# A change to a kernel

A Trainium2 kernel in raw Bass. Each change is traced through the code before it is run; then its result is given, and at the end why.

## The inputs

From the reference program:

~~~python
kernel_name = 'mk_hybrid_d1_jaxref_r4_de6e15'
~~~

The reference program's inputs, by name, type and shape:

~~~text
L0_attn_a_x: float32 [8, 512, 256]
L0_attn_a_ln1_g: float32 [256]
L0_attn_a_ln1_b: float32 [256]
L0_attn_a_ln2_g: float32 [256]
L0_attn_a_ln2_b: float32 [256]
L0_attn_a_rms_w: float32 [256]
L0_attn_a_in_proj_w: float32 [256, 512]
L0_attn_a_conv_w: float32 [256, 4]
L0_attn_a_conv_b: float32 [256]
L0_attn_a_x_proj_w: float32 [256, 96]
L0_attn_a_dt_proj_w: float32 [64, 256]
L0_attn_a_dt_proj_b: float32 [256]
L0_attn_a_A_log: float32 [256, 16]
L0_attn_a_D_param: float32 [256]
L0_attn_a_out_proj_w: float32 [256, 256]
L0_attn_a_ffn_w1: float32 [256, 1024]
L0_attn_a_ffn_b1: float32 [1024]
L0_attn_a_ffn_w2: float32 [1024, 256]
L0_attn_a_ffn_b2: float32 [256]
L0_attn_b_w_att_val: float32 [16, 16, 16]
L0_attn_b_wv_w: float32 [256, 256]
L0_attn_b_wv_b: float32 [256]
L0_attn_b_out_w: float32 [256, 256]
L0_attn_b_out_b: float32 [256]
L0_ffn_wf: float32 [256, 256]
L0_ffn_uf: float32 [256, 256]
L0_ffn_bf: float32 [256]
L0_ffn_wi: float32 [256, 256]
L0_ffn_ui: float32 [256, 256]
L0_ffn_bi: float32 [256]
L0_ffn_wc: float32 [256, 256]
L0_ffn_uc: float32 [256, 256]
L0_ffn_bc: float32 [256]
L0_ffn_wo: float32 [256, 256]
L0_ffn_uo: float32 [256, 256]
L0_ffn_bo: float32 [256]
L0_ffn_in_c: float32 [256]
~~~

## The kernel

This version passes the check below. Parts that the changes do not touch are left out, as marked.

~~~python
import numpy as np
import concourse.bass as bass
from concourse import mybir
from contextlib import ExitStack
F32 = mybir.dt.float32
BF16 = mybir.dt.bfloat16
ALU = mybir.AluOpType
ACT = mybir.ActivationFunctionType
AXIS = mybir.AxisListType
P = 128
D = 256
NB, L = 8, 512
NT = L // P
NF = D // P
NS = 16
SG = 4
EB = P // SG
NJ = D // EB
TAPS = 4
# ... lines 20 to 25 left out
EPS = 1e-5
# ... lines 27 to 38 left out
NU = 2 * NB
NSC = HU * NT
class Count:
    def __init__(self, sem):
        self.sem, self.n = sem, 0
    def up(self, ins, by=1):
        ins.then_inc(self.sem, by)
        self.n += by
def first_uses():
# ... lines 48 to 52 left out
    for i in range(-2, NB + 2):
        mid, front, back, gate = (0 <= i + d < NB for d in (1, 2, -1, -2))
        if mid:
            use("act", "xi", i + 1, 2)
        if back:
# ... lines 58 to 62 left out
        if mid:
            use("act", "z", i + 1, 2)
        if back:
            use("act", "bturn", i - 1, 2)
        if mid:
            use("act", "xp", i + 1, 1)
        if back:
            use("act", "ffn", i - 1, 4)
        if mid:
            use("act", "dt", i + 1, 2)
        if back:
# ... lines 74 to 76 left out
        if back:
            use("dve", "ffn_out", i - 1, 2)
        if gate:
            use("dve", "gf", i - 2, 2)
        if front:
            use("act", "fturn", i + 2, 2)
    return place, who
def second_uses():
# ... lines 85 to 88 left out
    for p in range(-4, NU):
        b, odd = p // 2, p % 2
        end, front, gate = 0 <= p - 1 < NU, odd and b + 2 < NB, 0 <= b - 1 < NB
# ... lines 92 to 96 left out
        if front:
# ... lines 98 to 101 left out
        if front:
            use(("q", b + 2, 0), "act")
            use(("q", b + 2, 1), "act")
        if odd and gate:
            for name in ("gc", "gf"):
# ... lines 107 to 127 left out
    use(("gf", last, 1), "act")
# ... lines 129 to 131 left out
def build(nc, t_in, out):
    ctx = ExitStack()
    with ctx:
        sem = lambda name: ctx.enter_context(nc.semaphore(name))
# ... lines 136 to 158 left out
        feat = lambda v: v.rearrange("p (f t) -> p f t", f=NF)
# ... lines 160 to 163 left out
        half_bias, in_c2, conv_half, A_neg = sb("half_bias", 4), sb("in_c2", NF), sb("conv_half", 10), sb("A_neg", NJ * SG)
        c_state = sb("c_state", NF, L)
# ... lines 166 to 169 left out
        f_stats, f_mv, f_neg, f_rs, f_nb = sb("f_stats", NT, 6), sb("f_mv", NT, 2), sb("f_neg", NT), sb("f_rs", 2, NT), sb("f_nb", 2, NT)
        f_sq = sb("f_sq", NT)
        bg_stats, bg_mv, bg_neg, bg_rs, bg_nb = ([sb(f"{n}{i}", *shape) for i in range(2)] for n, shape in (
            ("bg_stats", (NT, 6)), ("bg_mv", (NT, 2)), ("bg_neg", (NT,)), ("bg_rs", (NT,)), ("bg_nb", (NT,))))
        col = lambda name, i=0: vec[:, VEC[name][0] + i:VEC[name][0] + i + 1]
        row = lambda name: rows[:, ROWS.index(name), :]
        over_tiles = lambda r: r.unsqueeze(1).to_broadcast([P, NT, D])
# ... lines 177 to 181 left out
        K0, K1 = (sb1(f"back{i}", NT * D) for i in range(2))
# ... lines 183 to 188 left out
        x_front, xi_pad = sb1("x_front", NT, D), sb1("xi_pad", NF, TAPS - 1 + L)
        sz = [sb1(f"sz{i}", NF, L) for i in range(2)]
        dbc, dd_out = sb1("dbc", L), sb1("dd_out", NF, 2, L)
# ... lines 192 to 197 left out
        T0, T1 = (sb1(f"front{i}", NT * D) for i in range(2))
        mid0, mid1 = (sb1(f"middle{i}", NT * D) for i in range(2))
# ... lines 200 to 231 left out
        w_small, w_mamba, w_ffn, w_gate, w_att = (sem(f"w_{n}") for n in ("small", "mamba", "ffn", "gate", "att"))
        dve_own, act_own, pool_own = sem("dve_own"), sem("act_own"), sem("pool_own")
        set_bias, set_A, exp_A, set_pool, c_init = (sem(n) for n in ("set_bias", "set_A", "exp_A", "set_pool", "c_init"))
        x_in, xh_sent = [sem(f"x_in{i}") for i in range(2)], [sem(f"xh_sent{i}") for i in range(4)]
        x_back_in, xh_back_in = sem("x_back_in"), sem("xh_back_in")
        bc_sent, bc_in = [sem(f"bc_sent{i}") for i in range(2)], [sem(f"bc_in{i}") for i in range(2)]
        dd_sent, dd_in = sem("dd_sent"), [sem(f"dd_in{i}") for i in range(NSLOT)]
# ... lines 239 to 246 stand in the diff
        b_var, b_rstd, h2_ok, xs_ok, n_var, n_rstd, xr_ok, gth_ok, c_new = (sem(n) for n in (
            "b_var", "b_rstd", "h2_ok", "xs_ok", "n_var", "n_rstd", "xr_ok", "gth_ok", "c_new"))
        set_gate, cuo_pe, cuo_ok = sem("set_gate"), sem("cuo_pe"), sem("cuo_ok")
        c2_init, x2_in, xwo_in = sem("c2_init"), [sem(f"x2_in{i}") for i in range(2)], [sem(f"xwo_in{i}") for i in range(2)]
        xc2_ok, th2_ok, x2_ok, a_var, a_rstd, xa_ok, x2b_ok = (sem(n) for n in ("xc2_ok", "th2_ok", "x2_ok", "a_var", "a_rstd", "xa_ok", "x2b_ok"))
        m2_pe, m2_act, m2_dve, cast_ok, sub_ok, v_ok = (sem(n) for n in ("m2_pe", "m2_act", "m2_dve", "cast_ok", "sub_ok", "v_ok"))
# ... lines 253 to 261 left out
        ring = lambda *name: bank(5 + PLACE1[name] % 3)
        def ring_done(e, *name):
            e.wait_ge(r_pe, PLACE1[name] + 1)
# ... lines 265 to 284 left out
        def sp_first(e):
            x_tile = lambda b: t_in["x"][b].rearrange("(t p) d -> p t d", p=P)
            e.dma_start(vec, t_in["vec"]).then_inc(w_small, 16)
            e.dma_start(x_front, x_tile(0)).then_inc(x_in[0], 16)
# ... lines 289 to 302 left out
            def bc_load(b, q):
# ... lines 304 to 306 left out
                src = bc_dram[b % 2].rearrange("(c s q g) t -> s q c (g t)", c=2, s=SG, q=2)
                for c in range(2):
                    e.dma_start(bcb[q][:, c].rearrange("p g t -> p (g t)"),
                                src[:, q, c].unsqueeze(0).to_broadcast([EB, SG, 2 * L])).then_inc(bc_in[q], 16)
            def dd_load(b, j):
# ... lines 312 to 318 left out
                e.dma_start(ddb[n % NSLOT], dd_dram[b % 2][j * EB:(j + 1) * EB].unsqueeze(1)
                            .to_broadcast([EB, SG, 2, L])).then_inc(dd_in[n % NSLOT], 16)
            for i in range(-2, NB + 2):
                s, mid, front, back, gate = (0 <= i + d < NB for d in (0, 1, 2, -1, -2))
# ... lines 323 to 326 left out
                if back:
# ... lines 328 to 338 left out
                if mid:
# ... lines 340 to 351 left out
                if mid:
                    b = i + 1
                    e.wait_ge(du_ok, b + 1)
# ... lines 355 to 358 left out
                    e.dma_start(dd_dram[b % 2].rearrange("(f p) c t -> p f c t", p=P), dd_out).then_inc(dd_sent, 16)
                if front:
# ... lines 361 to 364 left out
                    e.dma_start(rows_of(xh_dram[b % 4]), x_front).then_inc(xh_sent[b % 4], 16)
                    if b + 1 < NB:
                        e.wait_ge(xh_sent[b % 4], 16 * (b // 4 + 1))
                        e.dma_start(x_front, x_tile(b + 1)).then_inc(x_in[(b + 1) % 2], 16)
                    if b == 0:
                        more_weights()
                if mid:
# ... lines 372 to 374 left out
                if back:
                    ring_out(e, "ffn_out", i - 1, 1)
                    e.dma_start(rows_of(x1_dram[i - 1]), x_back).then_inc(x1_sent[(i - 1) % 2], 16)
        def dve_first(e, own):
            e.wait_ge(w_small, 64)
            c0 = VEC["bf"][0]
            e.tensor_scalar(half_bias, vec[:, c0:c0 + 4], 0.5, None, ALU.mult).then_inc(set_bias, 1)
            c1 = VEC["conv_w"][0]
            own.up(e.tensor_scalar(conv_half, vec[:, c1:c1 + 10], 0.5, None, ALU.mult))
            c2 = VEC["in_c"][0]
            e.tensor_scalar(in_c2, vec[:, c2:c2 + NF], 2.0, None, ALU.mult).then_inc(set_bias, 1)
            e.wait_ge(exp_A, 1)
            e.tensor_scalar(A_neg, A_neg, -1.0, None, ALU.mult).then_inc(set_A, 1)
            def moments(src, st, m):
                for t in range(NT):
                    ins = e.bn_stats(st[:, t, :], src[:, t, :])
                own.up(ins)
# ... lines 392 to 426 stand in the diff
                e.wait_ge(conv_ok, 2 * b + 2)
                if b >= 2:
                    ring_done(e, "out", b - 2, 1)
                    e.wait_ge(du_ok, b - 1)
                e.scalar_tensor_tensor(xc[b % 2], dd_out[:, :, 0, :], 1.0, feat(mid0), ALU.add, ALU.mult).then_inc(xc_ok, 1)
            def mid_sz(b):
                e.wait_ge(tanh_ok, 2 * b + 2)
                e.scalar_tensor_tensor(sz[b % 2], dd_out[:, :, 1, :], 1.0, sz[b % 2], ALU.add, ALU.mult).then_inc(sz_ok, 1)
# ... lines 435 to 444 stand in the diff
                h, a = hb[n % NHB], dA[n % 2]
                to = h if u in POOL_HC else a
                e.wait_ge(bx_ok, n + 1)
                for g in range(2):
                    e.wait_ge(dA_ok, 2 * n + g + 1)
                    e.tensor_tensor_scan(to[:, g, :], a[:, g, :], h[:, g, :], 0.0, ALU.mult, ALU.add).then_inc(scan_ok, 1)
                if u not in POOL_HC:
                    e.wait_ge(scan_ok, 2 * n + 2)
                    e.tensor_tensor(h, a, bcb[q][:, 1, :, :], ALU.mult).then_inc(hc_dve, 1)
            def gated(b, f):
                x = xc[b % 2][:, f, :]
                e.wait_ge(sum_pe, 4 * b + 2 * f + 2)
                e.wait_ge(du_ok, b + 1)
                own.up(e.scalar_tensor_tensor(bank(4), x, col("D", f), bank(4), ALU.mult, ALU.add))
                e.wait_ge(own.sem, own.n)
                e.wait_ge(sz_ok, b + 1)
                e.tensor_tensor(x, bank(4), sz[b % 2][:, f, :], ALU.mult).then_inc(yT_ok, 1)
            def back_sum(b):
                e.wait_ge(xh_back_in, 16 * (b + 1))
                for u in range(2):
                    tiles = slice(2 * u, 2 * u + 2)
                    ring_done(e, "out", b, u)
                    e.tensor_tensor(xh_back[:, tiles, :], halves(ring("out", b, u)), xh_back[:, tiles, :], ALU.add).then_inc(r_dve, 1)
            def back_moments(b):
                ring_out(e, "out", b, 1)
                if b > 0:
                    e.wait_ge(h2_ok, b)
                norm_moments(xh_back, 0, b_var)
            def back_new(b):
                e.wait_ge(xs_ok, b + 1)
                for u in range(2):
                    tiles = slice(2 * u, 2 * u + 2)
                    ring_done(e, "ffn_out", b, u)
                    e.tensor_tensor(x_back[:, tiles, :], halves(ring("ffn_out", b, u)), x_back[:, tiles, :], ALU.add).then_inc(r_dve, 1)
# ... lines 479 to 482 left out
            def gate_in(b):
                ring_out(e, "gi", b, 1)
                for f in range(NF):
                    e.wait_ge(gth_ok, 4 * b + f + 1)
                    e.scalar_tensor_tensor(feat(X1)[:, f, :], feat(X1)[:, f, :], 1.0, ring("gc", b, f), ALU.add, ALU.mult).then_inc(r_dve, 1)
            def gate_state(b):
                if b == 0:
                    e.wait_ge(c_init, 1 + NF)
# ... lines 491 to 497 stand in the diff
            for i in range(-2, NB + 2):
                s, mid, front, back, gate = (0 <= i + d < NB for d in (0, 1, 2, -1, -2))
                for u in range(NUNIT):
                    if s:
# ... lines 502 to 513 stand in the diff
                        mid_sz(i + 1)
                    if u == 6 and front:
                        front_moments(i + 2)
                    if u == 10 and mid:
                        mid_soft(i + 1)
                    if u == 11 and s:
# ... lines 520 to 527 stand in the diff
                        gate_state(i - 2)
                if i == -1:
                    e.wait_ge(w_gate, 64)
                    e.tensor_scalar(uh, uh, 0.5, None, ALU.mult).then_inc(set_gate, 1)
                    e.tensor_scalar(uo, uo, 0.5, None, ALU.mult).then_inc(set_gate, 1)
        def act_first(e, own):
            e.wait_ge(w_small, 64)
            c2 = VEC["A_log"][0]
            e.activation(A_neg, vec[:, c2:c2 + NJ * SG], ACT.Exp).then_inc(exp_A, 1)
            e.wait_ge(set_A, 1)
            e.wait_ge(set_bias, 2)
            e.wait_ge(set_pool, 2)
            def front_apply(b):
                e.wait_ge(f_rstd, 2 * b + 1)
                if b > 0:
                    ring_done(e, "fturn", b - 1, 1)
# ... lines 544 to 549 stand in the diff
            def front_square(b):
                e.wait_ge(h_ok, b + 1)
                for t in range(NT):
                    ins = e.activation(tok(T1)[:, t, :], tok(T0)[:, t, :], ACT.Square, accum_out=f_sq[:, t:t + 1])
                ins.then_inc(sq_ok, 1)
            def front_rms(b):
                e.wait_ge(f_rstd, 2 * b + 2)
                e.wait_ge(xh_ok, b + 1)
                for t in range(NT):
                    ins = e.activation(tok(T0)[:, t, :], tok(T0)[:, t, :], ACT.Copy, scale=f_sq[:, t:t + 1])
                ins.then_inc(m_ok, 1)
            def front_turned(b):
                for f in range(NF):
                    ring_done(e, "fturn", b, f)
                    e.activation(feat(T1)[:, f, :], ring("fturn", b, f), ACT.Copy, scale=col("rms_w", f)).then_inc(r_act, 1)
            def mid_xi(b):
                for f in range(NF):
# ... lines 567 to 572 stand in the diff
                    ring_done(e, "z", b, f)
                    if b >= 2:
                        e.wait_ge(yT_ok, 2 * (b - 2) + 2)
                    e.activation(sz[b % 2][:, f, :], ring("z", b, f), ACT.Copy, scale=0.5).then_inc(r_act, 1)
            def mid_th(b):
                e.wait_ge(conv_ok, 2 * b + 2)
                if b > 0:
                    e.wait_ge(dd_sent, 16 * b)
                e.activation(dd_out[:, :, 0, :], feat(mid0), ACT.Tanh).then_inc(tanh_ok, 1)
            def mid_tz(b):
                ring_out(e, "z", b, 1)
                e.activation(dd_out[:, :, 1, :], sz[b % 2], ACT.Tanh).then_inc(tanh_ok, 1)
            def mid_dbc(b):
                ring_done(e, "xp", b, 0)
                if b > 0:
                    e.wait_ge(bc_sent[(b - 1) % 2], 16 * ((b - 1) // 2 + 1))
                e.activation(dbc[0:NR, :], ring("xp", b, 0)[0:NR, :], ACT.Copy).then_inc(r_act, 1)
            def mid_dt(b):
                for f in range(NF):
                    ring_done(e, "dt", b, f)
                    e.activation(feat(mid0)[:, f, :], ring("dt", b, f), ACT.Abs, bias=col("dt_b", f))
                    e.activation(feat(mid1)[:, f, :], ring("dt", b, f), ACT.Relu, bias=col("dt_b", f)).then_inc(r_act, 1)
            def mid_soft(b):
                ring_out(e, "dt", b, 1)
                own.up(e.activation(mid0, mid0, ACT.Exp, scale=-1.0))
                e.wait_ge(own.sem, own.n)
                e.wait_ge(sz_ok, b + 1)
                own.up(e.activation(dd_out[:, :, 1, :], feat(mid0), ACT.Identity, bias=1.0))
                e.wait_ge(own.sem, own.n)
                e.wait_ge(xc_ok, b + 1)
                e.activation(dd_out[:, :, 0, :], dd_out[:, :, 1, :], ACT.Ln).then_inc(soft_ok, 1)
            def decay(b, u):
# ... lines 605 to 612 left out
                for g in range(2):
                    a = (4 * f + jj) * SG + 2 * q + g
                    e.activation(dA[n % 2][:, g, :], ddb[k % NSLOT][:, 0, :], ACT.Exp, scale=A_neg[:, a:a + 1]).then_inc(dA_ok, 1)
            def apply(src, dst, which, done):
                for t in range(NT):
                    ins = e.activation(dst[:, t, :], src[:, t, :], ACT.Identity, scale=bg_rs[which][:, t:t + 1], bias=bg_nb[which][:, t:t + 1])
                ins.then_inc(done, 1)
            def back_apply(b):
                e.wait_ge(b_rstd, b + 1)
                if b > 0:
                    ring_done(e, "ffn_out", b - 1, 1)
                apply(xh_back, tok(K0), 0, h2_ok)
            def back_turned(b):
                for f in range(NF):
                    ring_done(e, "bturn", b, f)
                    e.activation(feat(K1)[:, f, :], ring("bturn", b, f), ACT.Identity, scale=col("ln2_g", f),
                                 bias=col("ln2_b", f)).then_inc(r_act, 1)
            def back_relu(b, c):
                name, k = ffn(c)
                ring_done(e, name, b, k)
                if c == 6 and b > 0:
                    e.wait_ge(xwo1_sent[(b - 1) % 2], 16 * ((b - 1) // 2 + 1))
                e.activation(relu[c], ring(name, b, k), ACT.Relu, bias=col("ffn_b1", c)).then_inc(r_act, 1)
# ... lines 636 to 638 left out
            def gate_turned(b):
                for f in range(NF):
                    ring_done(e, "gturn", b, f)
                    e.activation(feat(X0)[:, f, :], ring("gturn", b, f), ACT.Copy).then_inc(r_act, 1)
            def gate_xwo(b):
                for u in range(2):
                    ring_done(e, "xwo", b, u)
                    e.activation(tok(G2)[:, 2 * u:2 * u + 2, :], halves(ring("xwo", b, u)), ACT.Copy).then_inc(r_act, 1)
            def gate_i(b):
                for f in range(NF):
                    ring_done(e, "gi", b, f)
                    e.activation(feat(X1)[:, f, :], ring("gi", b, f), ACT.Tanh, bias=half_bias[:, 2 + f:3 + f], scale=0.5).then_inc(r_act, 1)
            def gate_c(b):
                for f in range(NF):
                    ring_done(e, "gc", b, f)
                    e.activation(ring("gc", b, f), ring("gc", b, f), ACT.Tanh, bias=col("bc", f), scale=1.0).then_inc(gth_ok, 1)
            def gate_f(b):
                for f in range(NF):
                    ring_done(e, "gf", b, f)
                    e.activation(ring("gf", b, f), ring("gf", b, f), ACT.Tanh, bias=half_bias[:, f:f + 1], scale=0.5).then_inc(gth_ok, 1)
            for i in range(-2, NB + 2):
                s, mid, front, back, gate = (0 <= i + d < NB for d in (0, 1, 2, -1, -2))
                if s:
                    decay(i, 0)
                for u in range(NUNIT):
                    if s and u + 1 < NUNIT:
                        decay(i, u + 1)
                    if u == 0 and gate:
                        gate_apply(i - 2)
                    if u == 0 and mid:
# ... lines 669 to 682 stand in the diff
                    if u == 6 and back:
                        back_turned(i - 1)
                    if u == 6 and mid:
                        mid_dbc(i + 1)
                    if u == 7 and back:
                        for c in range(4):
                            back_relu(i - 1, c)
                    if u == 8 and mid:
                        mid_dt(i + 1)
                    if u == 8 and back:
                        back_relu(i - 1, 4)
# ... lines 694 to 704 stand in the diff
                        front_square(i + 2)
                    if u == 13 and front:
                        front_rms(i + 2)
                    if u == 15 and gate:
                        gate_f(i - 2)
                    if u == 15 and front:
                        front_turned(i + 2)
        def pool_first(e, own):
            e.memset(neg_half, -0.5).then_inc(set_pool, 1)
            e.memset(xi_pad[:, :, 0:TAPS - 1], 0.0).then_inc(set_pool, 1)
            e.memset(c_state, 0.0).then_inc(c_init, 1)
            e.wait_ge(w_small, 64)
            e.wait_ge(set_bias, 2)
            e.wait_ge(set_pool, 1)
            for f in range(NF):
# ... lines 720 to 734 stand in the diff
            def front_scale(b):
                e.wait_ge(h_raw, b + 1)
# ... lines 737 to 746 stand in the diff
            def bx(b, u):
                f, q, jj = UNITS[u]
                n, k = NUNIT * b + u, NJ * b + 4 * f + jj
                e.wait_ge(dd_in[k % NSLOT], 16 * (k // NSLOT + 1))
                e.wait_ge(bc_in[q], 32 * (b + 1))
                if n >= NHB:
                    e.wait_ge(sum_pe, (n - NHB) // 4 + 1)
                e.tensor_tensor(hb[n % NHB], ddb[k % NSLOT][:, 1:2, :].to_broadcast([P, 2, L]), bcb[q][:, 0, :, :],
                                ALU.mult).then_inc(bx_ok, 1)
            def hC(b, u):
# ... lines 757 to 759 left out
                e.tensor_tensor(hb[n % NHB], hb[n % NHB], bcb[q][:, 1, :, :], ALU.mult).then_inc(hc_pool, 1)
            def back_residual(b):
                e.wait_ge(x_back_in, 16 * (b + 1))
                own.up(e.tensor_tensor(x_back, x_back, over_tiles(row("ffn_b2")), ALU.add))
                e.wait_ge(own.sem, own.n)
                ring_out(e, "out", b, 1)
                e.tensor_tensor(x_back, x_back, xh_back, ALU.add).then_inc(xs_ok, 1)
            AHEAD = 3
            for i in range(-2, NB + 2):
                s, mid, front, back, gate = (0 <= i + d < NB for d in (0, 1, 2, -1, -2))
                if s:
# ... lines 771 to 780 stand in the diff
                        back_residual(i - 1)
                    if u == 6 and mid:
                        e.wait_ge(sz_ok, i + 2)
                    if u == 6 and front:
                        front_power(i + 2)
                    if s and u in POOL_HC:
                        hC(i, u)
                    if u == 10 and mid:
                        mid_du(i + 1)
                    if u == 9 and front:
# ... lines 791 to 796 stand in the diff
                        bx(i, u + AHEAD)
        def pe_first(e):
            e.wait_ge(w_small, 64)
            def turn(src, f, to):
                for t in range(NT):
                    ins = e.transpose(to[:, t * P:(t + 1) * P], src[:, t, f * P:(f + 1) * P], ident)
# ... lines 803 to 811 left out
            def turned(name, b, src):
                for f in range(NF):
                    ring_free(e, name, b, f)
                    turn(tok(src), f, ring(name, b, f)).then_inc(r_pe, 1)
            def front(b):
                e.wait_ge(m_ok, b + 1)
                turned("fturn", b, T0)
            def mid_in(b, name, part):
# ... lines 820 to 822 left out
                for f in range(NF):
                    ring_free(e, name, b, f)
                    w = slice(part * D + f * P, part * D + (f + 1) * P)
                    product(ring(name, b, f), [(w_in[:, k, w], feat(T1)[:, k, :]) for k in range(NF)]).then_inc(r_pe, 1)
            def mid_xp(b):
                e.wait_ge(xc_ok, b + 1)
                ring_free(e, "xp", b, 0)
                product(ring("xp", b, 0)[0:NR, :], [(w_xp[:, k, :], xc[b % 2][:, k, :]) for k in range(NF)]).then_inc(r_pe, 1)
            def mid_dt(b):
                ring_out(e, "xp", b, 0)
                for f in range(NF):
                    ring_free(e, "dt", b, f)
                    product(ring("dt", b, f), [(w_dt[0:RANK, f * P:(f + 1) * P], dbc[0:RANK, :])]).then_inc(r_pe, 1)
# ... lines 836 to 846 left out
            def back_out(b):
                e.wait_ge(yT_ok, 2 * b + 2)
                for u in range(2):
                    ring_free(e, "out", b, u)
                    token_product(ring("out", b, u), u, xc[b % 2], w_out).then_inc(r_pe, 1)
# ... lines 852 to 854 left out
            def back_first(b, c):
# ... lines 856 to 861 left out
                product(ring(name, b, k), [(w1[:, j, c * P:(c + 1) * P], feat(K1)[:, j, :]) for j in range(NF)]).then_inc(r_pe, 1)
            def back_second(b, u):
                ring_out(e, "ffn4", b, 3)
                ring_free(e, "ffn_out", b, u)
                for t in (2 * u, 2 * u + 1):
                    ins = product(halves(ring("ffn_out", b, u))[:, t % 2, :],
# ... lines 868 to 872 left out
            def gate_xwo(b):
                if b == 0:
                    e.wait_ge(w_gate, 64)
                ring_out(e, "gturn", b, 1)
                for u in range(2):
                    ring_free(e, "xwo", b, u)
                    token_product(ring("xwo", b, u), u, feat(X0), wo).then_inc(r_pe, 1)
            def gate_one(b, name, g):
# ... lines 881 to 885 left out
                for f in range(NF):
                    ring_free(e, name, b, f)
                    w = slice(g * D + f * P, g * D + (f + 1) * P)
                    product(ring(name, b, f), [(wx[:, j, w], feat(X0)[:, j, :]) for j in range(NF)]
                            + [(uh[:, j, w], c_state[:, j, :]) for j in range(NF)]).then_inc(r_pe, 1)
            for i in range(-2, NB + 2):
                s, mid, front_, back, gate = (0 <= i + d < NB for d in (0, 1, 2, -1, -2))
                if back:
                    sums(i - 1, 3)
                if mid:
                    mid_in(i + 1, "xi", 0)
                if back:
                    back_out(i - 1)
                if gate:
                    gate_turn(i - 2)
                    gate_xwo(i - 2)
                    gate_one(i - 2, "gi", 1)
                if mid:
                    mid_in(i + 1, "z", 1)
                if back:
                    back_turn(i - 1)
                if mid:
# ... lines 908 to 910 left out
                if back:
                    for c in range(4):
                        back_first(i - 1, c)
                if mid:
                    mid_dt(i + 1)
                if back:
# ... lines 917 to 922 left out
                if back:
# ... lines 924 to 926 left out
                if back:
                    back_second(i - 1, 1)
                if gate:
                    gate_one(i - 2, "gf", 0)
                if front_:
                    front(i + 2)
# ... lines 933 to 953 left out
        def sp_second(e):
# ... lines 955 to 1032 left out
            for b in range(NB):
                e.wait_ge(out_ok, b + 1)
                src = out_x[b] if b < NB - 1 else x2[b % 3]
                e.dma_start(out[b].rearrange("(t p) d -> p t d", p=P), src).then_inc(out_sent[b % 2], 16)
            for i in range(2):
                e.wait_ge(out_sent[i], 16 * NB // 2)
        def dve_second(e, own):
            e.wait_ge(yT_ok, 2 * NB)
            e.wait_ge(w_att, 64)
            for u in range(2):
                e.wait_ge(cuo_pe, u + 1)
                e.tensor_tensor(cuo[:, 2 * u:2 * u + 2, :], halves(bank(5 + u)), att_rows[:, 2, :].unsqueeze(1).to_broadcast([P, 2, D]),
                                ALU.add).then_inc(cuo_ok, 1)
# ... lines 1046 to 1048 left out
            def spread(src, which, half):
                for t in (2 * half, 2 * half + 1):
                    ins = e.bn_stats(stats[which][:, t, :], src[:, t, :])
                own.up(ins)
            def spread_end(which, var):
                e.wait_ge(own.sem, own.n)
                for t in range(NT):
                    ins = e.bn_aggr(mv[which][:, t, :], stats[which][:, t, :])
                own.up(ins)
                e.wait_ge(own.sem, own.n)
                e.tensor_scalar(rstd[which].unsqueeze(2), mv[which][:, :, 1:2], EPS, None, ALU.add).then_inc(var, 1)
            def apply(src, dst, which, half):
                for t in (2 * half, 2 * half + 1):
                    ins = e.tensor_scalar(dst[:, t, :], src[:, t, :], mv[which][:, t, 0:1], rstd[which][:, t:t + 1],
                                          ALU.subtract, ALU.mult)
                return ins
            used = Count(max_dve)
            def top(p, s):
# ... lines 1067 to 1070 left out
                used.up(e.tensor_reduce(mx[u % 2][:, n:n + 1], bank(used.n % 2), AXIS.X, ALU.max))
            def minus(u):
# ... lines 1073 to 1075 left out
                used.up(e.tensor_scalar(nm[0:NSC, :], bank(used.n % 2)[0:NSC, 0:P], -1.0, None, ALU.mult))
                e.wait_ge(used.sem, used.n)
                own.up(e.tensor_copy(nm_parts[0:NSC, 0, :], nm[0:NSC, :]))
            def minus_part(u, c):
                e.wait_ge(own.sem, own.n)
                own.up(e.tensor_tensor(nm[0:NSC, :], nm[0:NSC, :], nm_parts[0:NSC, c - 1, :], ALU.subtract))
# ... lines 1082 to 1085 left out
                else:
                    own.up(ins)
# ... lines 1088 to 1092 left out
            def divide(u, k):
                misc_done(e, ("ends", u, k))
                p5 = misc(("ends", u, k)).rearrange("p (t h e) -> p t h e", t=2, e=VW)
                own.up(e.reciprocal(rden[:, 2 * k:2 * k + 2, :].unsqueeze(3), p5[:, :, :, HD:HD + 1]))
# ... lines 1097 to 1099 left out
                for t in (2 * k, 2 * k + 1):
                    ins = e.tensor_tensor(on[:, t, :].rearrange("p (h e) -> p h e", e=HD), p5[:, t % 2, :, 0:HD],
                                          rden[:, t, :].unsqueeze(2).to_broadcast([P, HU, HD]), ALU.mult)
                ins.then_inc(m2_dve, 1)
            def x3_add(b, k):
# ... lines 1105 to 1108 left out
                ins = e.tensor_tensor(x2[b % 3][:, tiles, :], halves(misc(("o", b, k))), x2[b % 3][:, tiles, :], ALU.add)
# ... lines 1110 to 1118 left out
            def first_x2():
                e.wait_ge(cuo_ok, 2)
                e.wait_ge(xwo_in[0], 16)
                e.tensor_tensor(xw[0], xw[0], cuo, ALU.add).then_inc(xc2_ok, 1)
                e.wait_ge(th2_ok, 1)
                e.wait_ge(x2_in[0], 16)
                e.tensor_tensor(x2[0], xs[0], xw[0], ALU.add).then_inc(x2_ok, 1)
            def first_sub(c):
                if c == 1:
                    e.wait_ge(cast_ok, 3)
                    e.wait_ge(sub_ok, 2)
                    e.tensor_tensor(feat(H0), feat(A2), parts[0][:, 0, :, :], ALU.subtract).then_inc(sub_ok, 1)
                else:
                    e.wait_ge(cast_ok, 4)
                    e.tensor_tensor(parts[0][:, 2, :, :], feat(H0), parts[0][:, 1, :, :], ALU.subtract).then_inc(sub_ok, 1)
# ... lines 1134 to 1141 left out
            def first_cast(n, c):
                if c:
                    src = feat(A0 if n else H0)
                    e.wait_ge(sub_ok, 1 if n else 3)
                elif n == 1:
                    src = feat(A1)
                    misc_out(e, ("turn", 0, 1))
                else:
                    src = feat(A2)
                    misc_out(e, ("q", 0, 1))
                e.tensor_copy(parts[n][:, c, :, :], src).then_inc(cast_ok, 1)
            def v_add(b, t):
# ... lines 1154 to 1160 left out
                ins = e.tensor_tensor(v_sb[b % 2][:, t, :, 0:HD], ps[:, t % 2, :].rearrange("p (h e) -> p h e", e=HD),
                                      att_rows[:, 0, :].rearrange("p (h e) -> p h e", e=HD), ALU.add)
                if t % 2 == 1:
                    ins.then_inc(m2_dve, 1)
            def gate_p(b, f):
                misc_out(e, ("gi", b, f))
                misc_out(e, ("gc", b, f))
                e.scalar_tensor_tensor(feat(H0)[:, f, :], feat(H0)[:, f, :], 1.0, feat(H3)[:, f, :], ALU.add, ALU.mult).then_inc(p2_ok, 1)
            def gate_keep(b, f):
                misc_out(e, ("gf", b, f))
# ... lines 1171 to 1174 left out
                own.up(e.scalar_tensor_tensor(feat(H3)[:, f, :], feat(H3)[:, f, :], 1.0, c_state[:, f, :], ALU.add, ALU.mult))
            def gate_state(b, f):
                misc_done(e, ("gf", b, 1))
                e.wait_ge(own.sem, own.n)
                e.wait_ge(p2_ok, 2 * b + f + 1)
                e.scalar_tensor_tensor(c_state[:, f, :], feat(H3)[:, f, :], 0.5, feat(H0)[:, f, :], ALU.mult, ALU.add).then_inc(c2_new, 1)
            for p in range(-4, NU):
                b, odd = p // 2, p % 2
                end, front, gate, out_, val = 0 <= p - 1 < NU, b + 2 < NB, 0 <= b - 1 < NB, 0 <= b - 1 < NB, 0 <= b + 1 < NB
                for s in range(NSC):
                    if scores_at(p, s):
                        top(p, s)
                    if s in (0, 1) and odd and front:
# ... lines 1188 to 1219 left out
                    if s in (25, 26) and not odd and front:
# ... lines 1221 to 1223 left out
                    if s == 27 and not odd and front:
# ... lines 1225 to 1247 left out
            for f in range(NF):
                e.wait_ge(last_act, 3 + f)
                e.scalar_tensor_tensor(feat(H0)[:, f, :], feat(H0)[:, f, :], 1.0, feat(H3)[:, f, :], ALU.add, ALU.mult).then_inc(p2_ok, 1)
            for f in range(NF):
                if f == 0:
                    e.wait_ge(last_act, 5)
                else:
                    misc_out(e, ("gf", last, 1))
                own.up(e.scalar_tensor_tensor(feat(H3)[:, f, :], feat(H3)[:, f, :], 1.0, c_state[:, f, :], ALU.add, ALU.mult))
                gate_state(last, f)
            for u in range(2):
                e.wait_ge(cuo_pe, 3 + u)
                e.tensor_tensor(cuo[:, 2 * u:2 * u + 2, :], halves(bank(u)), att_rows[:, 2, :].unsqueeze(1).to_broadcast([P, 2, D]),
                                ALU.add).then_inc(cuo_ok, 1)
            def out_sum(b):
                if b == 0:
                    e.wait_ge(cuo_ok, 4)
                if b < last:
                    e.wait_ge(out_in[b], 32)
                    e.tensor_tensor(out_xwo[b], out_xwo[b], cuo, ALU.add).then_inc(out_dve, 1)
                else:
                    e.wait_ge(xwo2_sent[(b - 1) % 2], 16 * ((b - 1) // 2 + 1))
                    for k in range(2):
                        misc_done(e, ("xwo", b, k))
                        tiles = slice(2 * k, 2 * k + 2)
                        ins = e.tensor_tensor(tok(H2)[:, tiles, :], halves(misc(("xwo", b, k))), cuo[:, tiles, :], ALU.add)
                    ins.then_inc(out_dve, 1)
            def out_add(b):
                e.wait_ge(out_tanh, b + 1)
                x, y = (out_x[b], out_xwo[b]) if b < last else (x2[b % 3], tok(H2))
                e.tensor_tensor(x, x, y, ALU.add).then_inc(out_ok, 1)
# ... lines 1279 to 1284 left out
        def act_second(e, own):
# ... lines 1286 to 1289 left out
            def weigh(p, s):
# ... lines 1291 to 1294 left out
                e.activation(pw[n % NPW], bank(5 + n % 2), ACT.Exp, scale=HD ** -0.5).then_inc(exp_ok, 1)
# ... lines 1296 to 1309 left out
            def cast(b, n, c, f):
                if c == 0:
                    src = feat(A1 if n else A2)
                    misc_out(e, ("turn" if n else "q", b, f))
                else:
                    src = feat(A0)
# ... lines 1316 to 1319 left out
                ins = e.activation(parts[n][:, c, f, :], src[:, f, :], ACT.Copy)
# ... lines 1321 to 1330 left out
            def gate_xwo(b, k):
                if b > 0:
                    e.wait_ge(xwo2_sent[(b - 1) % 2], 16 * ((b - 1) // 2 + 1))
                misc_done(e, ("xwo", b, k))
                e.activation(tok(H2)[:, 2 * k:2 * k + 2, :], halves(misc(("xwo", b, k))), ACT.Copy).then_inc(m2_act, 1)
            def gate_act(b, f, name, dst, scale, bias):
                misc_done(e, (name, b, f))
                if name == "gf":
# ... lines 1339 to 1341 left out
                e.activation(feat(dst)[:, f, :], misc((name, b, f)), ACT.Tanh, bias=bias(f), scale=scale).then_inc(m2_act, 1)
            bias_i, bias_c, bias_f = lambda f: half_bias[:, 2 + f:3 + f], lambda f: col("bc", f), lambda f: half_bias[:, f:f + 1]
            for p in range(-4, NU):
                b, odd = p // 2, p % 2
                end, front, gate = 0 <= p - 1 < NU, b + 2 < NB, 0 <= b - 1 < NB
                split = odd and front and b + 2 > 0
                for s in range(NSC):
# ... lines 1349 to 1354 left out
                    if s in (8, 9) and odd and front:
# ... lines 1356 to 1360 left out
                    if s in (13, 14) and odd and front:
# ... lines 1362 to 1368 left out
                    if s == 19 and not odd and front:
# ... lines 1370 to 1376 left out
                    if s in (27, 29) and not odd and gate:
                        gate_xwo(b - 1, (s - 27) // 2)
                    if s in (26, 30) and odd and gate:
                        gate_act(b - 1, (s - 26) // 4, "gf", H3, 0.5, bias_f)
# ... lines 1381 to 1384 left out
            for n, (dst, scale, bias) in enumerate([(H0, 0.5, bias_i), (H3, 1.0, bias_c), (H3, 0.5, bias_f)]):
                for f in range(NF):
                    if n == 2:
                        e.wait_ge(p2_ok, 2 * last + f + 1)
                    if 2 * n + f < 5:
                        e.wait_ge(last_pe, 2 * n + f + 1)
                        e.activation(feat(dst)[:, f, :], bank(LAST_BANKS[2 * n + f]), ACT.Tanh, bias=bias(f), scale=scale).then_inc(last_act, 1)
                    else:
                        misc_done(e, ("gf", last, 1))
                        e.activation(feat(dst)[:, f, :], misc(("gf", last, 1)), ACT.Tanh, bias=bias(f), scale=scale).then_inc(m2_act, 1)
# ... lines 1395 to 1398 left out
        def pool_second(e, own):
# ... lines 1400 to 1413 left out
            def restart():
                e.memset(c_state, 0.0).then_inc(c2_init, 1)
                for f in range(NF):
                    e.wait_ge(c2_init, 1)
                    e.tensor_scalar(c_state[:, f, :], c_state[:, f, :], in_c2[:, f:f + 1], None, ALU.add).then_inc(c2_init, 1)
            def power(which, var, n, done):
                e.wait_ge(var, n)
                e.tensor_tensor(rstd[which], rstd[which], neg_half[:, 0:NT], ALU.pow).then_inc(done, 1)
            def front_xw(b):
# ... lines 1423 to 1425 left out
                e.tensor_tensor(xw[b % 2], xw[b % 2], cuo, ALU.add).then_inc(xc2_ok, 1)
            def front_x2(b):
# ... lines 1428 to 1432 left out
                e.tensor_tensor(x2[b % 3], xs[b % 2], xw[b % 2], ALU.add).then_inc(x2_ok, 1)
            def front_bias(b):
                e.wait_ge(xa_ok, 2 * b + 2)
                e.tensor_tensor(x2[b % 3], x2[b % 3], over_tiles(att_rows[:, 1, :]), ALU.add).then_inc(x2b_ok, 1)
            def sub(b, n, c):
                if c == 1:
# ... lines 1439 to 1443 left out
                    e.tensor_tensor(feat(A0), feat(A1 if n else A2), parts[n][:, 0, :, :], ALU.subtract).then_inc(sub_ok, 1)
                else:
                    e.wait_ge(cast_ok, 4 * b + (2 if n else 4))
                    e.tensor_tensor(parts[n][:, 2, :, :], feat(A0), parts[n][:, 1, :, :], ALU.subtract).then_inc(sub_ok, 1)
            for p in range(-4, NU):
                b, odd = p // 2, p % 2
                front, gate = b + 2 < NB, not odd and 0 <= b - 1 < NB
                if not odd and front and b + 2 > 0:
# ... lines 1452 to 1454 left out
                if not odd and front:
# ... lines 1456 to 1458 left out
                if odd and front:
# ... lines 1460 to 1471 left out
        def pe_second(e):
            def turn(src, f, to):
                for t in range(NT):
                    ins = e.transpose(to[:, t * P:(t + 1) * P], src[:, t, f * P:(f + 1) * P], ident)
# ... lines 1476 to 1492 left out
            def score(p, s):
# ... lines 1494 to 1499 left out
                used.up(e.matmul(bank(used.n % 2), qp[u % 3][0:NROW, h, t * P:(t + 1) * P], kp[u % 3][0:NROW, h, :], start=True, stop=True))
            def max_turn(u):
                e.wait_ge(max_dve, used.n - 1 if u + 1 < NU else used.n)
                used.up(e.transpose(bank(used.n % 2)[0:NSC, 0:P], mx[u % 2], ident))
# ... lines 1504 to 1562 left out
            def gate_xwo(b, t):
                if t == 0:
                    misc_out(e, ("gturn", b, 1))
                token_tile("xwo", b, t, feat(H1), wo)
# ... lines 1567 to 1578 left out
            for p in range(-4, NU):
                b, odd = p // 2, p % 2
                end, front, gate = 0 <= p - 1 < NU, odd and b + 2 < NB, 0 <= b - 1 < NB
                for s in range(NSC):
# ... lines 1583 to 1598 left out
                    if s in (7, 8) and front:
# ... lines 1600 to 1602 left out
                    if s in (11, 12) and front:
# ... lines 1604 to 1720 left out
~~~

## The check

Each version is built for the chip and then run in the instruction-level simulator with its race detector on. The run must end, and the outputs must be finite and agree with the reference within bounds. A version can fail by a data race, a semaphore race, a deadlock, NaN or inf, wrong values, a read of memory that it has not written, or a refusal by the build. The simulator fills memory that was never written with NaN and refuses most reads of bytes that still belong to an earlier tile.

## Change 1, to the kernel above

~~~diff
--- before.py
+++ after.py
@@ -239,8 +239,8 @@
         x1_sent, xwo1_sent = [sem(f"x1_sent{i}") for i in range(2)], [sem(f"xwo1_sent{i}") for i in range(2)]
         f_var, f_rstd, h_raw, h_ok, xn_ok, xh_ok, sq_ok, m_ok = (sem(n) for n in (
             "f_var", "f_rstd", "h_raw", "h_ok", "xn_ok", "xh_ok", "sq_ok", "m_ok"))
-        conv_ok, tanh_ok, xc_ok, sz_ok, soft_ok, d_ok, du_ok = (sem(n) for n in (
-            "conv_ok", "tanh_ok", "xc_ok", "sz_ok", "soft_ok", "d_ok", "du_ok"))
+        tap_ok, conv_ok, tanh_ok, xc_ok, sz_ok, soft_ok, part_ok, d_ok, du_ok = (sem(n) for n in (
+            "tap_ok", "conv_ok", "tanh_ok", "xc_ok", "sz_ok", "soft_ok", "part_ok", "d_ok", "du_ok"))
         bx_ok, dA_ok, scan_ok, hc_dve, hc_pool = (sem(n) for n in ("bx_ok", "dA_ok", "scan_ok", "hc_dve", "hc_pool"))
         sum_pe, yT_ok = sem("sum_pe"), sem("yT_ok")
         r_pe, r_act, r_dve = sem("r_pe"), sem("r_act"), sem("r_dve")
@@ -392,35 +392,24 @@
                 e.wait_ge(own.sem, own.n)
                 for t in range(NT):
                     ins = e.bn_aggr(m[:, t, :], st[:, t, :])
-                own.up(ins)
-                e.wait_ge(own.sem, own.n)
+                return ins
             def front_moments(b):
                 e.wait_ge(x_in[b % 2], 16 * (b // 2 + 1))
-                moments(x_front, f_stats, f_mv)
                 if b > 0:
                     e.wait_ge(xn_ok, b)
-                e.tensor_scalar(f_neg.unsqueeze(2), f_mv[:, :, 0:1], -1.0, None, ALU.mult)
-                e.tensor_scalar(f_rs[:, 0, :].unsqueeze(2), f_mv[:, :, 1:2], EPS, None, ALU.add)
-                e.tensor_scalar(f_rs[:, 1, :].unsqueeze(2), f_mv[:, :, 1:2], 1.0 + EPS, EPS * EPS, ALU.mult, ALU.add).then_inc(f_var, 1)
-            def front_square(b):
-                e.wait_ge(sq_ok, b + 1)
-                e.tensor_scalar(f_sq, f_sq, 1.0 / D, EPS, ALU.mult, ALU.add).then_inc(f_var, 1)
+                moments(x_front, f_stats, f_mv).then_inc(f_var, 1)
             def norm_moments(src, which, var):
-                moments(src, bg_stats[which], bg_mv[which])
-                e.tensor_scalar(bg_neg[which].unsqueeze(2), bg_mv[which][:, :, 0:1], -1.0, None, ALU.mult)
-                e.tensor_scalar(bg_rs[which].unsqueeze(2), bg_mv[which][:, :, 1:2], EPS, None, ALU.add).then_inc(var, 1)
+                moments(src, bg_stats[which], bg_mv[which]).then_inc(var, 1)
             def conv(b, f):
                 w = lambda k: conv_half[:, f * TAPS + k:f * TAPS + k + 1]
                 cv = feat(mid0)[:, f, :]
                 ring_out(e, "xi", b, f)
-                if b > 0 and f == 0:
-                    e.wait_ge(d_ok, b)
-                own.up(e.tensor_scalar(cv, xi_pad[:, f, TAPS - 1:], w(TAPS - 1), conv_half[:, 8 + f:9 + f], ALU.mult, ALU.add))
+                e.wait_ge(tap_ok, 2 * b + f + 1)
                 for k in range(TAPS - 1):
-                    e.wait_ge(own.sem, own.n)
                     ins = e.scalar_tensor_tensor(cv, xi_pad[:, f, k:k + L], w(k), cv, ALU.mult, ALU.add)
                     if k < TAPS - 2:
                         own.up(ins)
+                        e.wait_ge(own.sem, own.n)
                 ins.then_inc(conv_ok, 1)
             def mid_xc(b):
                 e.wait_ge(tanh_ok, 2 * b + 1)
@@ -435,10 +424,8 @@
             def mid_soft(b):
                 ln, w_ = dd_out[:, :, 0, :], dd_out[:, :, 1, :]
                 e.wait_ge(soft_ok, b + 1)
-                own.up(e.scalar_tensor_tensor(w_, w_, 1.0, feat(mid0), ALU.subtract, ALU.subtract))
-                own.up(e.tensor_tensor(ln, ln, feat(mid1), ALU.add))
-                e.wait_ge(own.sem, own.n)
-                e.tensor_tensor(ln, ln, w_, ALU.subtract).then_inc(d_ok, 1)
+                e.scalar_tensor_tensor(w_, w_, 1.0, feat(mid0), ALU.subtract, ALU.subtract).then_inc(part_ok, 1)
+                e.tensor_tensor(ln, ln, feat(mid1), ALU.add).then_inc(part_ok, 1)
             def scan(b, u):
                 f, q, jj = UNITS[u]
                 n = NUNIT * b + u
@@ -491,7 +478,7 @@
                 else:
                     e.wait_ge(c_new, b)
                 for f in range(NF):
-                    e.wait_ge(gth_ok, 4 * b + 4)
+                    e.wait_ge(gth_ok, 4 * b + 3 + f)
                     e.scalar_tensor_tensor(c_state[:, f, :], ring("gf", b, f), 1.0, c_state[:, f, :], ALU.add, ALU.mult).then_inc(r_dve, 1)
                 ring_out(e, "gf", b, 1)
                 e.scalar_tensor_tensor(c_state, c_state, 0.5, feat(X1), ALU.mult, ALU.add).then_inc(c_new, 1)
@@ -502,12 +489,12 @@
                         scan(i, u)
                     if u == 0 and back:
                         gated(i - 1, 1)
+                    if u == 1 and back:
+                        back_sum(i - 1)
                     if u == 2 and back:
-                        back_sum(i - 1)
+                        back_moments(i - 1)
                     if u in (1, 2) and mid:
                         conv(i + 1, u - 1)
-                    if u == 3 and back:
-                        back_moments(i - 1)
                     if u == 4 and mid:
                         mid_xc(i + 1)
                     if u == 6 and mid:
@@ -520,8 +507,6 @@
                         gated(i, 0)
                     if u == 11 and gate:
                         gate_in(i - 2)
-                    if u == 12 and front:
-                        front_square(i + 2)
                     if u == 14 and back:
                         back_new(i - 1)
                     if u == 15 and gate:
@@ -544,6 +529,7 @@
                 for t in range(NT):
                     ins = e.activation(tok(T0)[:, t, :], x_front[:, t, :], ACT.Identity, scale=f_rs[:, 1, t:t + 1], bias=f_nb[:, 1, t:t + 1])
                 ins.then_inc(h_raw, 1)
+            def front_norm(b):
                 for t in range(NT):
                     ins = e.activation(x_front[:, t, :], x_front[:, t, :], ACT.Identity, scale=f_rs[:, 0, t:t + 1], bias=f_nb[:, 0, t:t + 1])
                 ins.then_inc(xn_ok, 1)
@@ -567,6 +553,10 @@
                     ring_done(e, "xi", b, f)
                     if b > 0:
                         e.wait_ge(conv_ok, 2 * (b - 1) + f + 1)
+                    if b > 0 and f == 0:
+                        e.wait_ge(d_ok, b)
+                    e.activation(feat(mid0)[:, f, :], ring("xi", b, f), ACT.Identity, scale=conv_half[:, f * TAPS + TAPS - 1:f * TAPS + TAPS],
+                                 bias=conv_half[:, 8 + f:9 + f]).then_inc(tap_ok, 1)
                     e.activation(xi_pad[:, f, TAPS - 1:], ring("xi", b, f), ACT.Copy).then_inc(r_act, 1)
             def mid_z(b):
                 for f in range(NF):
@@ -669,14 +659,14 @@
                         mid_xi(i + 1)
                     if u == 2 and gate:
                         gate_turned(i - 2)
-                    if u == 2 and mid:
+                    if u == 2 and gate:
+                        gate_xwo(i - 2)
+                    if u == 3 and mid:
                         mid_th(i + 1)
-                    if u == 3 and gate:
-                        gate_xwo(i - 2)
+                    if u == 3 and back:
+                        back_apply(i - 1)
                     if u == 4 and gate:
                         gate_i(i - 2)
-                    if u == 4 and back:
-                        back_apply(i - 1)
                     if u == 5 and mid:
                         mid_z(i + 1)
                         mid_tz(i + 1)
@@ -694,11 +684,13 @@
                         back_relu(i - 1, 5)
                     if u == 8 and front:
                         front_apply(i + 2)
-                    if u == 9 and mid:
-                        mid_soft(i + 1)
                     if u == 9 and back:
                         back_relu(i - 1, 6)
                         back_relu(i - 1, 7)
+                    if u == 9 and mid:
+                        mid_soft(i + 1)
+                    if u == 10 and front:
+                        front_norm(i + 2)
                     if u == 11 and gate:
                         gate_c(i - 2)
                     if u == 11 and front:
@@ -720,15 +712,24 @@
                 e.wait_ge(c_init, 1)
                 e.tensor_scalar(c_state[:, f, :], c_state[:, f, :], in_c2[:, f:f + 1], None, ALU.add).then_inc(c_init, 1)
             def front_power(b):
-                e.wait_ge(f_var, 2 * b + 1)
+                e.wait_ge(f_var, b + 1)
+                own.up(e.tensor_scalar(f_rs[:, 0, :].unsqueeze(2), f_mv[:, :, 1:2], EPS, None, ALU.add))
+                own.up(e.tensor_scalar(f_rs[:, 1, :].unsqueeze(2), f_mv[:, :, 1:2], 1.0 + EPS, EPS * EPS, ALU.mult, ALU.add))
+                own.up(e.tensor_scalar(f_neg.unsqueeze(2), f_mv[:, :, 0:1], -1.0, None, ALU.mult))
+                e.wait_ge(own.sem, own.n)
                 own.up(e.tensor_tensor(f_rs, f_rs, neg_half.rearrange("p (a t) -> p a t", a=2), ALU.pow))
                 e.wait_ge(own.sem, own.n)
                 e.tensor_tensor(f_nb, f_neg.unsqueeze(1).to_broadcast([P, 2, NT]), f_rs, ALU.mult).then_inc(f_rstd, 1)
             def front_rms(b):
-                e.wait_ge(f_var, 2 * b + 2)
+                e.wait_ge(sq_ok, b + 1)
+                own.up(e.tensor_scalar(f_sq, f_sq, 1.0 / D, EPS, ALU.mult, ALU.add))
+                e.wait_ge(own.sem, own.n)
                 e.tensor_tensor(f_sq, f_sq, neg_half[:, 0:NT], ALU.pow).then_inc(f_rstd, 1)
             def norm_power(which, var, n, done):
                 e.wait_ge(var, n)
+                own.up(e.tensor_scalar(bg_rs[which].unsqueeze(2), bg_mv[which][:, :, 1:2], EPS, None, ALU.add))
+                own.up(e.tensor_scalar(bg_neg[which].unsqueeze(2), bg_mv[which][:, :, 0:1], -1.0, None, ALU.mult))
+                e.wait_ge(own.sem, own.n)
                 own.up(e.tensor_tensor(bg_rs[which], bg_rs[which], neg_half[:, 0:NT], ALU.pow))
                 e.wait_ge(own.sem, own.n)
                 e.tensor_tensor(bg_nb[which], bg_neg[which], bg_rs[which], ALU.mult).then_inc(done, 1)
@@ -737,10 +738,13 @@
                 own.up(e.tensor_tensor(tok(T0), tok(T0), over_tiles(row("ln1_g")), ALU.mult))
                 e.wait_ge(own.sem, own.n)
                 e.tensor_tensor(tok(T0), tok(T0), over_tiles(row("ln1_b")), ALU.add).then_inc(h_ok, 1)
+            def front_sum(b):
                 e.wait_ge(h_ok, b + 1)
                 e.wait_ge(xn_ok, b + 1)
                 e.tensor_tensor(x_front, x_front, tok(T0), ALU.add).then_inc(xh_ok, 1)
             def mid_du(b):
+                e.wait_ge(part_ok, 2 * b + 2)
+                e.tensor_tensor(dd_out[:, :, 0, :], dd_out[:, :, 0, :], dd_out[:, :, 1, :], ALU.subtract).then_inc(d_ok, 1)
                 e.wait_ge(d_ok, b + 1)
                 e.wait_ge(xc_ok, b + 1)
                 e.tensor_tensor(dd_out[:, :, 1, :], dd_out[:, :, 0, :], xc[b % 2], ALU.mult).then_inc(du_ok, 1)
@@ -771,10 +775,10 @@
                     for u in range(AHEAD):
                         bx(i, u)
                 for u in range(NUNIT):
+                    if u == 2 and back:
+                        norm_power(0, b_var, i, b_rstd)
                     if u in (1, 2) and mid:
                         e.wait_ge(conv_ok, 2 * (i + 1) + u)
-                    if u == 3 and back:
-                        norm_power(0, b_var, i, b_rstd)
                     if u == 4 and mid:
                         e.wait_ge(xc_ok, i + 2)
                     if u == 4 and back:
@@ -791,6 +795,7 @@
                         front_scale(i + 2)
                     if u == 12 and front:
                         front_rms(i + 2)
+                        front_sum(i + 2)
                     if u == 14 and back:
                         norm_power(1, n_var, i, n_rstd)
                     if s and u + AHEAD < NUNIT:
~~~

### Trace

1. The hunks, in order.
   - Semaphores: adds `tap_ok` and `part_ok`.
   - DVE moments: `moments` now returns its last `bn_aggr`, which carries `f_var` or the norm `var`. The DVE `f_neg/f_rs/bg_neg/bg_rs/f_sq` work and `front_square` are removed.
   - `conv`: the first tap is gone; it waits on `tap_ok`, and the `d_ok` wait is gone.
   - DVE `mid_soft`: two instructions on `part_ok`; the final subtract is gone.
   - `gate_state`: the wait changes from `4 * b + 4` to `4 * b + 3 + f` (PSUM ring "gf", SBUF `c_state`).
   - DVE loop: `back_sum` and `back_moments` one unit earlier.
   - ACT: `front_norm` split off; `mid_xi` gains an Identity into `mid0`; units reordered.
   - Pool: takes over the small arithmetic and the `d_ok` subtract; `front_sum` is split off `front_scale`; `norm_power` moves to u == 2.

2. Moments and `f_var`. `front_moments(b)` gives one increment, so `f_var` is b+1, and `front_power` waits `f_var, b + 1`. Could DVE overwrite `f_mv` for b=1 while Pool still reads it for b=0? DVE waits `xn_ok` ≥ 1. That comes from `front_norm(0)`, behind `f_rstd` ≥ 1, which Pool raises only after waiting for its three reads. The `e.wait_ge(xn_ok, b)` now before `moments` closes it.

3. Pool chains. In `front_power` three instructions raise own, then comes a wait, then pow, a wait, and the multiply. `f_sq` goes `sq_ok`, tensor_scalar, own wait, pow. `norm_power` has the same shape. All operands are SBUF tiles, so Pool may touch them. The Trainium skill warns that consecutive Pool instructions are not a barrier between cores; every dependent pair here has a semaphore wait between. `f_rstd` still rises 2 per b: 2b+1 from `front_power` at u=6 and 2b+2 from `front_rms` at u=12, as ACT expects.

4. `bg_mv[0]` reuse: `back_moments(b)` waits `h2_ok, b`, which follows `b_rstd`, which follows Pool's reads. For which=1 the caller is among omitted lines. The old code wrote `bg_rs[1]` inside the same call, so any wait protecting that write stood ahead of the call and covers the new `bg_mv` write as well.

5. `conv` and `mid_xi`. For b=0, f=0, ACT writes `mid0` from "xi" and raises `tap_ok` to 1; DVE waits 1. For f=1 the wait is 2; for b=7, f=1 it is 16, matching 2 per b. k=0 and k=1 each raise own and wait, and k=2 raises `conv_ok`. Is `conv_half` ready for ACT? It raises only `dve_own`, but the next DVE instruction, `in_c2`, raises `set_bias` to 2, and ACT waits `set_bias, 2`. DVE is strict FIFO by the Trainium skill's PSUM notes, and ACT also waits `set_A`, raised later still. Columns 3, 7 and 8, 9 are within the 10. The bank is read twice, and `r_act` sits on the second read of an in-order queue.

6. Does ACT's new write of `mid0` for b=1 collide with DVE's `mid_soft(0)` reading `mid0`? ACT waits `d_ok` ≥ 1, raised by Pool after `part_ok` ≥ 2, hence after both DVE reads. That `d_ok` comes one outer iteration earlier (Pool u=10), so no cycle forms.

7. `mid_du`: `part_ok` ≥ 2b+2, subtract in place into `dd_out[:, :, 0, :]`, wait `d_ok` ≥ b+1, then overwrite half 1. Its read of half 1 is done by then.

8. Front order: ACT `front_square` at u=11 waits `h_ok` from Pool u=9. Pool `front_rms` at u=12 waits `sq_ok`; `front_sum` then waits `xn_ok` from ACT u=10. ACT `front_rms` at u=13 waits `xh_ok`. Each wait looks back to an earlier unit, so no deadlock.

9. Moved back path: DVE u=1 sum, u=2 moments, Pool u=2 `norm_power`, ACT u=3 `back_apply`. At u=2 DVE issues `back_moments` before `conv`, and neither depends on the other's result. `back_sum` still precedes `gate_in` in the `r_dve` order.

10. `gate_state`. `gth_ok` gains 2 in `gate_c`, then 2 in `gate_f`: for b=0 the "gf" 0 tanh brings 3 and "gf" 1 brings 4. The new waits are 3 for f=0 and 4 for f=1, so the PSUM value each reads is ready. What else did the old wait for 4 protect? The instruction writes `c_state[:, f, :]` in place. PE reads `c_state` in `gate_one`: `[(uh[:, j, w], c_state[:, j, :]) for j in range(NF)]`, both j for each f. So the product for "gf" 1 reads `c_state[:, 0, :]`.

11. Under the new wait, the chain is: PE product "gf" 0 raises `r_pe`; ACT `gate_f` f=0 passes `ring_done`, runs tanh and raises `gth_ok` to 4b+3; DVE writes `c_state[:, 0, :]`. PE "gf" 1 is issued after "gf" 0 and needs only `ring_free`. Nothing in that chain waits for its end. Under the old wait, tanh "gf" 1 required `ring_done("gf", b, 1)`, hence PE's last read.

12. Does another line order them? `e.wait_ge(c_new, b)` concerns the previous state. `ring_out(e, "gf", b, 1)` stands after the loop. DVE's preceding `back_new` waits for "ffn_out", earlier on PE. Some PE lines for `sums` are omitted, but take i = NB+1 = 9, b = 7: only `gate` is true, so no scan, back, mid or front work adds waits. There PE runs "gf" 0 then "gf" 1, and DVE's f=0 write hangs on tanh "gf" 0 alone. The pair is unordered. PE's four 512-column matmuls for "gf" 1 start right behind "gf" 0, so overlap is possible too.

13. Weighing. The bookkeeping of counts, the new Pool chains and the `mid0` handover are closed by waits. The `c_state` write against the PE read of the same bytes is not, in every gate block and clearest in the last. Values may still come out right if PE finishes first, but the race detector should report the missing order. The forecast is a data race on `c_state`.

Verdict before the run: it fails with a data race (chance of passing: 6 in 100).

### Result

The version failed with a data race.

~~~text
RaceCondition: Single-core race (core 0)
WRITE(c_state) without proper synchronization with prior op READ(c_state) which is PE instruction #335, but this WRITE is only synchronized with PE instructions through #332.
Prior Instruction I-10005 :  PE Matmult out=[dt.float32@psum_set+3072:[[4096, 128], [1, 512]]] in=[dt.float32@c_state_set:[[1024, 128], [1, 512]], dt.float32@uh_set+128:[[1536, 128], [1, 128]]] start_tensor_calc=False stop_tensor_calc=False tile_size=(128, 128) tile_position=(0, 0) 
Current Instruction I-5217 : DVE TensorScalarPtr wait:S[gth_ok]>=3 out=[dt.float32@c_state_set:[[1024, 128], [1, 512]]] in=[dt.float32@psum_set+2560:[[4096, 128], [1, 512]], 1, dt.float32@c_state_set:[[1024, 128], [1, 512]]] op0=AluOpType.add reverse0=False op1=AluOpType.mult reverse1=False apply_transpose=False is_tensor_scalar_addr=False is_scalar_tensor_tensor=True is_tensor_tensor_scan=False negate_second_output=False  update:S[r_dve]++1
~~~

## Trying a fix

Steps 10 to 12 of the trace found this fault. The message's WRITE is the f=0 `c_state` update behind `gth_ok` >= 3; the READ, PE #335, belongs to product "gf" 1, while #332 ends "gf" 0. Both updates must again wait for 4b+4, which stands behind `ring_done("gf", b, 1)`.

~~~diff
--- before.py
+++ after.py
@@ -479,5 +479,5 @@
                     e.wait_ge(c_new, b)
                 for f in range(NF):
-                    e.wait_ge(gth_ok, 4 * b + 3 + f)
+                    e.wait_ge(gth_ok, 4 * b + 4)
                     e.scalar_tensor_tensor(c_state[:, f, :], ring("gf", b, f), 1.0, c_state[:, f, :], ALU.add, ALU.mult).then_inc(r_dve, 1)
                 ring_out(e, "gf", b, 1)
~~~

The count 4b+4 is reached only by the second `gate_f` tanh, which waits for the last "gf" product, so both `c_state` writes follow every PE read. The line is the one that passed before, and it adds no count or space; nothing on PE before that product waits for these writes. The remaining risk is a second fault in the reordered ACT, DVE or Pool work, such as the `mid0` handover or a semaphore shared by Pool increments, which this race hid. Chance of passing: 85 in 100.

The patched version passed the check.

The run confirms that 4b+4 orders both `c_state` writes behind PE's reads; it was not run on a chip. The patch cures the race but orders more than needed. Against "Both updates must again wait": f=1 already waited for 4b+4, and f=0 needs PE's "gf" 1 product, not its tanh, so that overlap is given up. That #332 ends "gf" 0 is likely, as `product` is left out. The patch takes the `gate_state` hunk back whole and leaves the other hunks in; none of those was tested alone.

## Why change 1 failed

The rule is the check's own: a write, in place or not, needs an ordering with every prior read of its bytes by another engine. Before the change, the count that stood for the second tanh was also the ordering behind PE's reads.

A chip could be harmed too: engines run independently and unsynchronised access to the same memory is a real hazard by the Trainium skill (its architecture overview). "gf" 1 could then read the half-updated state. Not run on a chip.

The trace in hindsight. The forecast was right, by the true cause. Steps 10 and 11 decided it. Recounted: `gth_ok` 3 and 4 for b = 0, `tap_ok` 16 for b = 7, `f_rstd` 2 per b, three taps with two own waits, i = 9 leaving only `gate` true. The race was reported in block b = 0; step 12's b = 7 trip is the same pair, not the one printed. Step 4 rested on a left-out caller, and step 12 touches left-out lines of `sums`. The patched version differs by one line, so the other changed handovers, among them `mid0` and the Pool chains, raised no report in the simulator.

To carry over. When a wait is loosened to match only the operand an instruction reads, list the other engines' reads and writes of the bytes it overwrites; here the stricter count also covered a later matmul's reads of `c_state`.
